# A change to a kernel

A Trainium2 kernel in raw Bass. Each change is traced through the code before it is run; then its result is given, and at the end why.

## The inputs

From the reference program:

~~~python
kernel_name = 'mk_decoder_postln_d1_seqx_r4_b943f8'
~~~

The reference program's inputs, by name, type and shape:

~~~text
x: float32 [32, 128, 256]
ctx_1024: float32 [32, 128, 256]
L0_attn_Wq: float32 [256, 256]
L0_attn_bq: float32 [256]
L0_attn_Wk: float32 [256, 256]
L0_attn_bk: float32 [256]
L0_attn_Wv: float32 [256, 256]
L0_attn_bv: float32 [256]
L0_attn_Wo: float32 [256, 256]
L0_attn_bo: float32 [256]
L0_attn_orf: float32 [64, 16]
L0_xattn_Wk: float32 [16, 16]
L0_xattn_Wq: float32 [16, 16]
L0_xattn_Wv: float32 [16, 16]
L0_ffn_w_gate: float32 [1024, 256]
L0_ffn_w_up: float32 [1024, 256]
L0_ffn_w_down: float32 [256, 1024]
~~~

## The kernel

This version passes the check below. Parts that the changes do not touch are left out, as marked.

~~~python
from contextlib import ExitStack
import concourse.bass as bass
from concourse import mybir
F32 = mybir.dt.float32
F16 = mybir.dt.float16
BF16 = mybir.dt.bfloat16
ACT = mybir.ActivationFunctionType
ALU = mybir.AluOpType
AX = mybir.AxisListType.X
P = 128
H = 16
D = 256
DK = D // H
M = 64
F = 1024
PAIRS = H // 2
# ... lines 17 to 25 left out
def decoder_kernel(nc: bass.Bass, x, ctx_in, Wq, bq, Wk, bk, Wv, bv, Wo, bo, orf,
# ... lines 27 to 29 left out
    with ExitStack() as stack:
        def sb(name, shape, dt=F32):
            return stack.enter_context(nc.sbuf_tensor(name, shape, dt))
        def bank(name):
            return stack.enter_context(nc.psum_tensor(name, [P, 512], F32))
        def sem(name):
            return stack.enter_context(nc.semaphore(name))
        idf = sb("idf", [P, P])
        idh = sb("idh", [P, P], F16)
# ... lines 39 to 42 left out
        kvmask = sb("kvmask", [P, PAIRS, 2, DV])
# ... lines 44 to 49 left out
        wq_hi = sb("wq_hi", [P, 2, 3 * D], F16)
        wq_lo = sb("wq_lo", [P, 2, 3 * D], F16)
# ... lines 52 to 54 left out
        orfp = sb("orfp", [P, 2, M], F16)
        gblk = sb("gblk", [P, 8, DK])
        wvp = sb("wvp", [P, 2, DK], F16)
# ... lines 58 to 69 left out
        orf_hi = sb("orf_hi", [96, 2, M], F16)
        xw_ld = sb("xw_ld", [DK, 3, DK])
        xwq_rep = sb("xwq_rep", [DK, 8, DK])
        xwv_rep = sb("xwv_rep", [DK, 8, DK])
        wv_hi = sb("wv_hi", [P, DK], F16)
        wv_lo = sb("wv_lo", [P, DK], F16)
        wv_a = sb("wv_a", [P, 2, DK])
        wv_b = sb("wv_b", [P, 2, DK])
        ffn_ld = sb("ffn_ld", [P, 3, 2048])
        ffn_q = sb("ffn_q", [P, 3, 2048], BF16)
        ffn_t = sb("ffn_t", [P, 2048])
        wsum = sb("wsum", [P, 3])
        xs = sb("xs", [P, 2, D])
        xr = sb("xr", [P, 2, D])
        xpk = sb("xpk", [P, 2, D], F16)
        xT = sb("xT", [P, 4, P], F16)
        qk = sb("qk", [P, 2 * H, DK])
        vv = sb("vv", [P, 2, H, 32])
        qk2 = sb("qk2", [P, 2 * H, DK])
        qk2h = sb("qk2h", [P, 2 * H, DK // 2])
        nrm = sb("nrm", [P, H, 2])
        pkA = sb("pkA", [P, H, 4, 32], F16)
        pkAT = sb("pkAT", [P, H, P], F16)
        phq = sb("phq", [P, 2, PAIRS, P])
        phk = sb("phk", [P, H, M + 1])
        vsum = sb("vsum", [P, 4])
        kvT = sb("kvT", [P, 4, M])
        kvm = sb("kvm", [P, PAIRS, 2, DV])
        rden = sb("rden", [P, H])
        att = sb("att", [P, H, DK])
        attT = sb("attT", [P, 2, P])
        xb = sb("xb", [P, 2, D])
        x1 = sb("x1", [P, 2, D])
        cs = sb("cs", [P, 2, D])
# ... lines 104 to 110 stand in the diff
        pT = sb("pT", [P, 2, 2, 4, P])
        oxT = sb("oxT", [P, 4, P])
        rsum = sb("rsum", [P, H])
        ox = sb("ox", [P, H, DK])
        x2 = sb("x2", [P, 2, D])
        amax = sb("amax", [P, 1])
        acl = sb("acl", [P, 1])
        arec = sb("arec", [P, 1])
        aq = sb("aq", [P, 1])
        sgate = sb("sgate", [P, 2])
        sprod = sb("sprod", [P, 2])
        xm = sb("xm", [P, 2, D])
        xq = sb("xq", [P, 2, D], BF16)
        xqT = sb("xqT", [P, 2, P], BF16)
        th = sb("th", [P, 2, 512])
        g1 = sb("g1", [P, 2, 512])
        hh = sb("hh", [P, 2, 512])
        hmax2 = sb("hmax2", [P, 2])
        hmax = sb("hmax", [P, 1])
        hcl = sb("hcl", [P, 1])
        hrec = sb("hrec", [P, 1])
        hqs = sb("hqs", [P, 2])
        sdown = sb("sdown", [P, 2])
        hm = sb("hm", [P, 2, 512])
        hq = sb("hq", [P, 2, 512], BF16)
        hqT = sb("hqT", [P, 8, P], BF16)
        ot = sb("ot", [P, 2, D])
        y = [sb(f"y{n}", [P, 2, D]) for n in "123"]
        st = [sb(f"st{n}", [P, 6]) for n in "123"]
        mv = [sb(f"mv{n}", [P, 2, 2]) for n in "123"]
        ve = [sb(f"ve{n}", [P, 1]) for n in "123"]
        rs = [sb(f"rs{n}", [P, 1]) for n in "123"]
        nm = [sb(f"nm{n}", [P, 1]) for n in "123"]
        nmr = [sb(f"nmr{n}", [P, 1]) for n in "123"]
        pb = [bank(f"bank{i}") for i in range(8)]
        at_s0a = pb[0][:, :]
        at_g0 = pb[0][:, :]
        at_u1 = pb[0][:, :]
        at_st0a = pb[0][:, :]
        at_phk1 = pb[1][:, :]
        at_s1b = pb[1][:, :]
        at_mT = pb[1][:, 0:64]
        at_st1b = pb[1][:, :]
        at_s0b = pb[2][:, :]
# ... lines 155 to 157 left out
        at_xq = pb[3][:, 0:128]
        at_phq0 = pb[3][:, :]
        at_vh = pb[3][:, 0:256]
        at_v = pb[3][:, 0:256]
        at_st1a = pb[3][:, :]
        at_s1a = pb[4][:, :]
        at_u0 = pb[4][:, :]
        at_kv = pb[4][:, 0:256]
        at_num = pb[4][:, 0:H * DV]
        at_pv = pb[5][:, :]
        at_ox = pb[5][:, :]
        at_kvT = pb[5][:, 0:4 * (M + 1)]
        at_t = pb[5][:, 0:256]
        at_phq1 = pb[6][:, :]
        at_aT = pb[6][:, 0:256]
        at_dn = pb[6][:, 0:256]
        at_xT = pb[6][:, 0:256]
        at_qk = pb[7][:, :]
        at_x1T = pb[7][:, 0:256]
        at_st0b = pb[7][:, :]
        prep_bank = (pb[0], pb[2])
        qk_pairs = qk[:, :, :].rearrange("p (c h) d -> p c (h d)", h=2)
        w_in, orf_in, xw_in, b_in = (sem(n) for n in ("w_in", "orf_in", "xw_in", "b_in"))
        ffn_in = [sem(f"ffn_in{n}") for n in range(3)]
        ids, masks, zeroed = sem("ids"), sem("masks"), sem("zeroed")
        wsums, wmeans, scales, ternary, ffn_ps, ffn_out = (
            sem(n) for n in ("wsums", "wmeans", "scales", "ternary", "ffn_ps", "ffn_out"))
        rep, prep, prep_ps, prep_ev = sem("rep"), sem("prep"), sem("prep_ps"), sem("prep_ev")
        x_in, r_in, c_in, stored = ([sem(f"{n}{i}") for i in range(2)] for n in ("x_in", "r_in", "c_in", "stored"))
        done = {name: sem("s_" + name) for name in (
            "xhi xlo xb xTp xT qkm vm qk v sq nf nr nhi nlo hi lo phq0 phq1 ephq0 ephq1 phk0 phk1 ephk0 "
            "ephk1 kvs vsm kve kvp kvm nump rd at aTp aT wo ad1 y1 rs1 x1 chi clo vhp vh x1Tp x1T tm "
            "thi tlo s0 s1 m0 m1 mTp mT st0 st1 p0 p1 pv0 pv1 oxT oxp rx oxn ya2 y2 rs2 x2 am ac ar sg "
            "qnt xqf xqTp xqT g0 u0 g1 u1 th0 th1 gl0 hu0 hh0 gl1 hu1 hh1 hx hc hr sd hs hm0 hm1 hq0 "
# ... lines 192 to 198 stand in the diff
        def wait(eng, name, t, off=0):
            v = t + off + 1
            if isinstance(v, int):
                v = min(v, TILES)
            if not isinstance(v, int) or v > 0:
                eng.wait_ge(done[name], v)
        def wait_ahead(eng, t, *producers):
            counts = [t + off + 1 for _, off in producers]
            counts = [v if isinstance(v, int) else eng.to_reg(v) for v in counts]
            eng.wait_ge(ids, 3)
            for (name, _), v in zip(producers, counts):
                if not isinstance(v, int) or v > 0:
                    eng.wait_ge(done[name], v)
        def landed(eng, semaphores, t, par):
            eng.wait_ge(semaphores[par], t * 8 - par * 8 + 16)
        def go(step, i, par, lag):
            t = i - lag
            if not isinstance(t, int) or 0 <= t < TILES:
                step(t, (par + lag) % 2)
        def run(eng, iteration, lags=LAGS, first=FIRST, between={}):
            for i in range(first):
                iteration(i, i % 2)
                for prepare in between.get(i, ()):
                    prepare()
            with eng.Fori(first, TILES - 1, 2) as i:
                iteration(i, 0)
                iteration(i + 1, 1)
            for i in range(TILES, TILES + lags):
                iteration(i, i % 2)
        block = stack.enter_context(nc.Block())
        @block.sync
        def _(sp):
            for n, w in enumerate((Wq, Wk, Wv, Wo)):
                sp.dma_start(wld[:, n, :, :], w.rearrange("(o p) i -> p o i", p=P)).then_inc(w_in, 16)
            for n, b in enumerate((bq, bk, bv)):
                sp.dma_start(bqkv[:, n * D:(n + 1) * D],
                             b.rearrange("(a n) -> a n", a=1).to_broadcast([P, D])).then_inc(b_in, 16)
            sp.dma_start(bob[:, :], bo.rearrange("(a n) -> a n", a=1).to_broadcast([P, D])).then_inc(b_in, 16)
            def load_x(t, par):
                wait(sp, "xlo", t, -2)
                sp.dma_start(xs[:, par, :], x[t]).then_inc(x_in[par], 16)
            def load_r(t, par):
                wait(sp, "xb", t, -2)
                sp.dma_start(xr[:, par, :], x[t]).then_inc(r_in[par], 16)
            def load_c(t, par):
                wait(sp, "clo", t, -2)
                sp.dma_start(cs[:, par, :], ctx_in[t]).then_inc(c_in[par], 16)
            def store(t, par):
                wait(sp, "ot", t)
                sp.dma_start(out[t], ot[:, par, :]).then_inc(stored[par], 16)
            def transpose(o, i, name, par):
                sp.dma_start_transpose(o, i).then_inc(moved[name][par], 16)
            def qT(t, par):
                wait_ahead(sp, t, ("phq0", -1))
                transpose(pkAT[:, 0:PAIRS, :], pkA[:, 0:PAIRS, :, :].rearrange("p c r d -> p (c r d)"), "qT", par)
            def kT(t, par):
                wait_ahead(sp, t, ("lo", 0), ("nlo", 0), ("phk1", -1))
                transpose(pkAT[:, PAIRS:H, :], pkA[:, PAIRS:H, :, :].rearrange("p c r d -> p (c r d)"), "kT", par)
            def cT_(t, par):
# ... lines 258 to 265 stand in the diff
            def iteration(i, par):
                go(load_c, i, par, 4)
                go(load_x, i, par, 0)
                go(cT_, i, par, 5)
# ... lines 270 to 275 stand in the diff
            run(sp, iteration)
            for par in range(2):
                sp.wait_ge(stored[par], 16 * TILES // 2)
        @block.gpsimd
        def _(pool):
            g = nc.gpsimd
            eye = dict(compare_op=ALU.not_equal, fill=1.0, base=0, pattern=[[-1, P]], channel_multiplier=1)
            for m in (idf, idh, idb):
                g.memset(m[:, :], 0.0).then_inc(zeroed, 1)
            g.memset(mask8[:, :], 1.0).then_inc(zeroed, 1)
            g.memset(kvmask[:, :, :, :], 1.0).then_inc(zeroed, 1)
            g.memset(pkT[:, :, :, :], 0.0).then_inc(zeroed, 1)
            g.memset(pkC[:, :, :, :], 0.0).then_inc(zeroed, 1)
            g.memset(ctxv[:, :, :, :], 0.0).then_inc(zeroed, 1)
            g.memset(negm[:, :, :], 0.0).then_inc(zeroed, 1)
            g.memset(epsc[:, :], PHI_EPS).then_inc(zeroed, 1)
            g.memset(onesf[:, :], 1.0).then_inc(zeroed, 1)
            g.memset(mhalf[:, :], -0.5).then_inc(zeroed, 1)
            g.memset(mone[:, :], -1.0).then_inc(zeroed, 1)
            g.memset(lneps[:, :], LN_EPS).then_inc(zeroed, 1)
            g.memset(nmagic[:, :], -MAGIC).then_inc(zeroed, 1)
            g.memset(pkA[:, :, :, :], 0.0).then_inc(zeroed, 1)
            g.memset(phk[:, :, M:M + 1], PHI_EPS).then_inc(zeroed, 1)
            g.memset(vv[:, :, :, :], 0.0).then_inc(zeroed, 1)
            pool.wait_ge(zeroed, 18)
            for m in (idf, idh, idb):
                g.affine_select(out=m[:, :], in_=m[:, :], **eye).then_inc(ids, 1)
            g.memset(ctxv[:, :, :, DK:DV], 1.0).then_inc(masks, 1)
            g.memset(vv[:, :, :, DK:DV], 1.0).then_inc(masks, 1)
            g.affine_select(out=mask8[:, :], in_=mask8[:, :], compare_op=ALU.is_ge, fill=0.0, base=0,
# ... lines 306 to 321 stand in the diff
                wait(pool, "xTp", t, -1)
                g.tensor_tensor(xpk[:, 0, :], xs[:, par, :], onesf[:, 0:1].to_broadcast([P, D]),
                                ALU.mult).then_inc(done["xhi"], 1)
            def xlo(t, par):
                wait(pool, "xhi", t)
                g.tensor_tensor(xpk[:, 1, :], xs[:, par, :], xpk[:, 0, :], ALU.subtract).then_inc(done["xlo"], 1)
            def xb_(t, par):
                landed(pool, r_in, t, par)
                g.tensor_tensor(xb[:, par, :], xr[:, par, :], bob[:, :], ALU.add).then_inc(done["xb"], 1)
            def nf(t, par):
                wait(pool, "sq", t)
                g.tensor_tensor(qk2h[:, :, :], qk2[:, :, 0:DK // 2], qk2[:, :, DK // 2:DK], ALU.add).then_inc(
                    done["nf"], 1)
            def lo(t, par):
                wait(pool, "hi", t)
                g.tensor_tensor(pkA[:, :, 1, :], qk_pairs, pkA[:, :, 0, :], ALU.subtract).then_inc(done["lo"], 1)
            def ya2(t, par):
                wait(pool, "oxn", t)
                g.tensor_tensor(y[1][:, par, :], ox[:, :, :].rearrange("p h d -> p (h d)"), x1[:, par, :],
                                ALU.add).then_inc(done["ya2"], 1)
            def rstd(n, t, par):
                g.tensor_tensor(ve[n - 1][:, :], mv[n - 1][:, par, 1:2], lneps[:, :], ALU.add).then_inc(
                    done[f"ve{n}"], 1)
                g.tensor_tensor(nm[n - 1][:, :], mv[n - 1][:, par, 0:1], mone[:, :], ALU.mult).then_inc(
                    done[f"nm{n}"], 1)
                wait(pool, f"ve{n}", t)
                g.tensor_tensor(rs[n - 1][:, :], ve[n - 1][:, :], mhalf[:, :], ALU.pow).then_inc(done[f"pw{n}"], 1)
                wait(pool, f"nm{n}", t)
                wait(pool, f"pw{n}", t)
                g.tensor_tensor(nmr[n - 1][:, :], nm[n - 1][:, :], rs[n - 1][:, :], ALU.mult).then_inc(
                    done[f"rs{n}"], 1)
            def rs1(t, par):
                wait(pool, "y1", t)
                rstd(1, t, par)
            def rs2(t, par):
# ... lines 357 to 362 left out
            def chi(t, par):
                landed(pool, c_in, t, par)
                wait_moved(pool, "cT", t, par, -1)
                c3 = cs[:, par, :].rearrange("p (h d) -> p h d", h=H)
                g.tensor_tensor(pkC[:, :, 0:2, :], c3.unsqueeze(2).to_broadcast([P, H, 2, DK]),
                                onesf[:, 0:1].unsqueeze(2).unsqueeze(3).to_broadcast([P, H, 2, DK]),
                                ALU.mult).then_inc(done["chi"], 1)
            def clo(t, par):
                wait(pool, "chi", t)
                c3 = cs[:, par, :].rearrange("p (h d) -> p h d", h=H)
                g.tensor_tensor(pkC[:, :, 3, :], c3, pkC[:, :, 0, :], ALU.subtract).then_inc(done["clo"], 1)
            def xqf(t, par):
                wait(pool, "qnt", t)
                g.tensor_tensor(xq[:, par, :], xm[:, par, :], nmagic[:, :].to_broadcast([P, D]),
                                ALU.add).then_inc(done["xqf"], 1)
            def hq0(t, par):
                wait(pool, "hm0", t)
                g.tensor_tensor(hq[:, 0, :], hm[:, 0, :], nmagic[:, :].to_broadcast([P, 512]),
                                ALU.add).then_inc(done["hq0"], 1)
            def hq1(t, par):
                wait(pool, "hm1", t)
                g.tensor_tensor(hq[:, 1, :], hm[:, 1, :], nmagic[:, :].to_broadcast([P, 512]),
                                ALU.add).then_inc(done["hq1"], 1)
            def iteration(i, par):
# ... lines 387 to 399 left out
                go(clo, i, par, 4)
            run(pool, iteration)
        @block.scalar
        def _(act):
            sc = nc.scalar
# ... lines 405 to 413 left out
            def copy(o, i, name, scale=1.0):
                sc.activation(o, i, ACT.Copy, scale=scale).then_inc(done[name], 1)
            for n in range(4):
                act.wait_ge(prep_ps, n + 1)
                src = pb[n][:, :].rearrange("p (c o) -> p c o", c=2)
                if n < 3:
                    sc.activation(wq_hi[:, :, n * D:(n + 1) * D], src, ACT.Copy, scale=WSCALE).then_inc(prep_ev, 1)
                else:
                    sc.activation(woT[:, :, :], src, ACT.Copy).then_inc(prep_ev, 1)
            def evacuate_ffn(halves):
                for n in halves:
                    act.wait_ge(ffn_ps, n + 1)
                    src = prep_bank[n % 2][:, :].bitcast(BF16)
                    if n < 4:
                        sc.activation((gateT, upT)[n // 2][:, n % 2, :], src, ACT.Copy).then_inc(ffn_out, 1)
                    else:
                        k = 4 * (n - 4)
                        sc.activation(downT[:, k:k + 4, :], src.rearrange("p (c o) -> p c o", c=4),
                                      ACT.Copy).then_inc(ffn_out, 1)
# ... lines 433 to 436 left out
            def xT_(t, par):
                wait(act, "xTp", t)
                copy(xT[:, :, :], at_xT.bitcast(F16).rearrange("p (c t) -> p c t", c=4), "xT")
            def sq(t, par):
                wait(act, "qk", t)
                sc.activation(qk2[:, :, :], qk[:, :, :], ACT.Square).then_inc(done["sq"], 1)
            def hi(t, par):
                wait_moved(act, "qT", t, par, -1)
                wait_moved(act, "kT", t, par, -1)
                copy(pkA[:, :, 0:3:2, :], qk_pairs.unsqueeze(2).to_broadcast([P, H, 2, 32]), "hi")
            def layernorm_apply(n, par, o, name):
                sc.activation(o, y[n - 1][:, par, :], ACT.Identity, bias=nmr[n - 1][:, :],
# ... lines 449 to 454 left out
                wait(act, "rs2", t)
                wait(act, "ad3", t, -2)
                layernorm_apply(2, par, x2[:, par, :], "x2")
            def ot_(t, par):
                wait(act, "rs3", t)
                if not isinstance(t, int) or t >= 2:
                    landed(act, stored, t - 2, par)
                layernorm_apply(3, par, ot[:, par, :], "ot")
            def features(o, i, name, parts=4):
                sc.activation(o, i.rearrange("p (c t) -> p c t", c=parts), ACT.Exp, scale=0.5).then_inc(done[name], 1)
            def ephq0(t, par):
                wait(act, "phq0", t)
                features(phq[:, par, 0:4, :], at_phq0, "ephq0")
            def ephq1(t, par):
                wait(act, "phq1", t)
                features(phq[:, par, 4:8, :], at_phq1, "ephq1")
            def ephk0(t, par):
                wait(act, "phk0", t)
                features(phk[:, 0:PAIRS, 0:M], at_phk0, "ephk0", PAIRS)
            def ephk1(t, par):
                wait(act, "phk1", t)
                features(phk[:, PAIRS:H, 0:M], at_phk1, "ephk1", PAIRS)
            def aT(t, par):
                wait(act, "aTp", t)
                copy(attT[:, :, :], at_aT.rearrange("p (c t) -> p c t", c=2), "aT")
            def x1T_(t, par):
                wait(act, "x1Tp", t)
                copy(x1T[:, :, :], at_x1T.rearrange("p (c t) -> p c t", c=2), "x1T")
            def thi(t, par):
                wait(act, "tm", t)
                copy(pkT[:, :, 0:4:3, :],
                     at_t.rearrange("p (h d) -> p h d", h=H).unsqueeze(2).to_broadcast([P, H, 2, DK]), "thi")
            def vh(t, par):
                wait(act, "vhp", t)
# ... lines 489 to 499 stand in the diff
                              scale=0.25).then_inc(done[name], 1)
            def p0(t, par):
                wait(act, "st0", t)
                softmax_exp(0, at_st0a, at_st0b, "p0")
            def p1(t, par):
                wait(act, "st1", t)
                softmax_exp(1, at_st1a, at_st1b, "p1")
            def oxT_(t, par):
                wait(act, "pv1", t)
                copy(oxT[:, :, :], at_pv.rearrange("p (c t) -> p c t", c=4), "oxT")
            def xqT_(t, par):
                wait(act, "xqTp", t)
                copy(xqT[:, :, :], at_xq.bitcast(BF16).rearrange("p (c t) -> p c t", c=2), "xqT")
            def th0(t, par):
                wait(act, "g0", t)
                wait(act, "sg", t)
                sc.activation(th[:, 0, :], at_g0, ACT.Tanh, scale=sgate[:, par:par + 1]).then_inc(done["th0"], 1)
            def th1(t, par):
                wait(act, "g1", t)
                sc.activation(th[:, 1, :], at_g1, ACT.Tanh, scale=sgate[:, par:par + 1]).then_inc(done["th1"], 1)
            def hm0(t, par):
                sc.activation(hm[:, 0, :], hh[:, 0, :], ACT.Copy, bias=MAGIC,
                              scale=hqs[:, par:par + 1]).then_inc(done["hm0"], 1)
            def hm1(t, par):
                wait(act, "hs", t)
                sc.activation(hm[:, 1, :], hh[:, 1, :], ACT.Copy, bias=MAGIC,
                              scale=hqs[:, par:par + 1]).then_inc(done["hm1"], 1)
            def iteration(i, par):
                go(hi, i, par, 2)
                go(hm1, i, par, 9)
                go(ephk0, i, par, 3)
                go(hm0, i, par, 9)
                go(oxT_, i, par, 7)
                go(ephk1, i, par, 3)
                go(xqT_, i, par, 8)
                go(ephq1, i, par, 3)
                go(th0, i, par, 8)
                go(ephq0, i, par, 3)
                go(x1_, i, par, 5)
                go(th1, i, par, 8)
                go(aT, i, par, 4)
                go(vh, i, par, 6)
                go(x1T_, i, par, 5)
                go(mT, i, par, 6)
                go(sq, i, par, 1)
                go(thi, i, par, 5)
                go(ot_, i, par, 10)
                go(x2_, i, par, 7)
                go(p0, i, par, 6)
                go(p1, i, par, 6)
                go(xT_, i, par, 0)
            run(act, iteration, between={1: (evacuate_gate,), 2: (evacuate_rest,)})
        @block.vector
        def _(dve):
            v = nc.vector
            dve.wait_ge(orf_in, 16)
            v.tensor_copy(orf_rep[:, :, :], orf_ld[:, :].unsqueeze(1).to_broadcast([M, 6, DK])).then_inc(rep, 1)
# ... lines 557 to 563 stand in the diff
            dve.wait_ge(prep, 2)
            for n in range(3):
                dve.wait_ge(prep_ev, n + 1)
                cols = slice(n * D, (n + 1) * D)
                v.scalar_tensor_tensor(wq_lo[:, :, cols], pb[n][:, :].rearrange("p (c o) -> p c o", c=2), WSCALE,
                                       wq_hi[:, :, cols], ALU.mult, ALU.subtract).then_inc(rep, 1)
            dve.wait_ge(prep_ps, 5)
            v.tensor_tensor(orf_blk[:, :, :], pb[4][0:96, 0:M].unsqueeze(1).to_broadcast([96, 2, M]),
                            mask2[0:96, :].unsqueeze(2).to_broadcast([96, 2, M]), ALU.mult).then_inc(prep, 1)
            dve.wait_ge(prep, 3)
            v.tensor_copy(orf_hi[:, :, :], orf_blk[:, :, :]).then_inc(prep, 1)
            v.tensor_copy(orfp[0:64, :, :], orf_blk[0:64, :, :]).then_inc(prep, 1)
            dve.wait_ge(prep, 5)
            v.tensor_tensor(orfp[64:96, :, :], orf_blk[64:96, :, :], orf_hi[64:96, :, :],
                            ALU.subtract).then_inc(prep, 1)
            v.tensor_scalar(orfp[96:P, :, :], mask2[96:P, :].unsqueeze(2).to_broadcast([32, 2, M]), -0.25, None,
                            ALU.mult).then_inc(prep, 1)
            v.tensor_tensor(gblk[:, :, :], pb[4][:, 64:64 + DK].unsqueeze(1).to_broadcast([P, 8, DK]),
                            mask8[:, :].unsqueeze(2).to_broadcast([P, 8, DK]), ALU.mult).then_inc(prep, 1)
            wvT = pb[4][:, 96:96 + DK]
            v.tensor_scalar(wv_hi[:, :], wvT, WSCALE, None, ALU.mult).then_inc(prep, 1)
            dve.wait_ge(prep, 9)
            v.scalar_tensor_tensor(wv_lo[:, :], wvT, WSCALE, wv_hi[:, :], ALU.mult, ALU.subtract).then_inc(prep, 1)
            dve.wait_ge(prep, 10)
            v.tensor_tensor(wv_a[:, :, :], wv_hi[:, :].unsqueeze(1).to_broadcast([P, 2, DK]),
                            maskhi[:, :].unsqueeze(2).to_broadcast([P, 2, DK]), ALU.mult).then_inc(prep, 1)
            v.tensor_tensor(wv_b[:, :, :], wv_lo[:, :].unsqueeze(1).to_broadcast([P, 2, DK]),
                            mask8[:, 1:8:4].unsqueeze(2).to_broadcast([P, 2, DK]), ALU.mult).then_inc(prep, 1)
            dve.wait_ge(prep, 12)
            v.tensor_tensor(wvp[:, :, :], wv_a[:, :, :], wv_b[:, :, :], ALU.add).then_inc(prep, 1)
            for n in range(3):
                dve.wait_ge(ffn_in[n], 16)
                v.tensor_reduce(wsum[:, n:n + 1], ffn_ld[:, n, :], AX, ALU.add,
                                apply_absolute_value=True).then_inc(wsums, 1)
            def ffn_scales():
# ... lines 599 to 629 left out
            def v_(t, par):
                wait(dve, "vm", t)
                v.scalar_tensor_tensor(vv[:, par, :, 0:DK], at_v.rearrange("p (h d) -> p h d", h=H), 1.0 / WSCALE,
                                       bqkv[:, 2 * D:3 * D].rearrange("p (h d) -> p h d", h=H),
# ... lines 634 to 639 left out
            def nhi(t, par):
                wait_moved(dve, "qT", t, par, -1)
                wait_moved(dve, "kT", t, par, -1)
# ... lines 643 to 651 left out
            def kve(t, par):
                wait(dve, "vsm", t)
                v.tensor_tensor(kvT[:, :, :], at_k[:, :, 0:M], vsum[:, :].unsqueeze(2).to_broadcast([P, 4, M]),
                                ALU.add).then_inc(done["kve"], 1)
            def kvm_(t, par):
                wait(dve, "kvp", t)
                v.tensor_tensor(kvm[:, :, :, :],
                                at_kv.rearrange("p (c e) -> p c e", e=32)[:, :, 0:DV].unsqueeze(2).to_broadcast(
                                    [P, PAIRS, 2, DV]), kvmask[:, :, :, :], ALU.mult).then_inc(done["kvm"], 1)
            heads = at_num.rearrange("p (h d) -> p h d", h=H)
# ... lines 662 to 664 left out
            def at(t, par):
                wait(dve, "rd", t)
                v.tensor_tensor(att[:, :, :], heads[:, :, 0:DK],
                                rden[:, :].unsqueeze(2).to_broadcast([P, H, DK]), ALU.mult).then_inc(done["at"], 1)
# ... lines 669 to 684 left out
            def tlo(t, par):
                wait(dve, "thi", t)
                v.tensor_tensor(pkT[:, :, 1, :], at_t.rearrange("p (h d) -> p h d", h=H), pkT[:, :, 0, :],
                                ALU.subtract).then_inc(done["tlo"], 1)
# ... lines 689 to 693 left out
            def m0(t, par):
                wait(dve, "s0", t)
                maxima(0, at_s0a, at_s0b, "m0")
            def m1(t, par):
                wait(dve, "s1", t)
                maxima(1, at_s1a, at_s1b, "m1")
            o4 = at_ox.rearrange("p (h d) -> p h d", h=H)
# ... lines 701 to 703 left out
            def oxn(t, par):
                wait(dve, "rx", t)
                v.tensor_tensor(ox[:, :, :], o4[:, :, 0:DK],
                                rsum[:, :].unsqueeze(2).to_broadcast([P, H, DK]), ALU.mult).then_inc(done["oxn"], 1)
# ... lines 708 to 775 left out
            def iteration(i, par):
# ... lines 777 to 796 left out
                go(v_, i, par, 1)
                go(kvm_, i, par, 3)
                go(ad3, i, par, 9)
                go(tlo, i, par, 5)
                go(hh1, i, par, 8)
                go(ad1, i, par, 4)
                go(hx, i, par, 8)
                go(am, i, par, 7)
                go(hc, i, par, 8)
                go(nr, i, par, 1)
                go(ac, i, par, 7)
                go(hr, i, par, 8)
                go(nhi, i, par, 1)
                go(ar, i, par, 7)
                go(hs, i, par, 8)
                go(qnt, i, par, 7)
            run(dve, iteration, between={0: (quantise_gate,), 1: (quantise_rest,)})
        @block.tensor
        def _(pe):
            T = nc.tensor
            pe.wait_ge(ids, 3)
            pe.wait_ge(w_in, 64)
            for n in range(4):
                for c in range(2):
                    for o in range(2):
                        last = T.transpose(pb[n][:, c * D + o * P:c * D + (o + 1) * P],
                                           wld[:, n, o, c * P:(c + 1) * P], idf[:, :])
                last.then_inc(prep_ps, 1)
            pe.wait_ge(rep, 3)
            T.transpose(pb[4][0:96, 0:M], orf_rep[:, :, :].rearrange("m r d -> m (r d)"), idf[0:M, 0:M])
            T.matmul(pb[4][:, 64:64 + DK], xwq_rep[:, :, :].rearrange("e r d -> e (r d)"), xw_ld[:, 1, :],
                     start=True, stop=True)
            T.transpose(pb[4][:, 96:96 + DK], xwv_rep[:, :, :].rearrange("e r d -> e (r d)"),
                        idf[0:DK, 0:DK]).then_inc(prep_ps, 1)
# ... lines 831 to 837 stand in the diff
            def transpose_ffn(halves):
                for n in halves:
                    pe.wait_ge(ternary, 3 * (n // 2) + 3)
                    if n >= 2:
                        pe.wait_ge(ffn_out, n - 1)
                    dst = prep_bank[n % 2][:, :].bitcast(BF16)
                    for k in range(8):
                        if n < 4:
                            src = ffn_q[:, n // 2, k * D + (n % 2) * P:k * D + (n % 2 + 1) * P]
                        else:
                            src = ffn_q[:, 2, (k % 2) * F + (4 * (n - 4) + k // 2) * P:
                                        (k % 2) * F + (4 * (n - 4) + k // 2 + 1) * P]
                        last = T.transpose(dst[:, k * P:(k + 1) * P], src, idb[:, :])
                    last.then_inc(ffn_ps, 1)
            def transpose_gate():
                transpose_ffn((0, 1))
            def transpose_rest():
                transpose_ffn((2, 3, 4, 5))
                pe.wait_ge(ffn_out, 6)
            orf_pair = orfp[:, :, :].rearrange("p h m -> p (h m)")
            def xTp(t, par):
                wait(pe, "xlo", t)
                wait(pe, "ad3", t, -9)
                dst = at_xT.bitcast(F16)
                for k in range(4):
                    last = T.transpose(dst[:, k * P:(k + 1) * P], xpk[:, k // 2, (k % 2) * P:(k % 2 + 1) * P],
                                       idh[:, :])
                last.then_inc(done["xTp"], 1)
            def project(o, cols, name):
                n = 0
                for c in range(2):
                    for part, w in ((0, wq_hi), (0, wq_lo), (1, wq_hi)):
                        last = T.matmul(o, xT[:, 2 * part + c, :], w[:, c, cols], start=(n == 0), stop=(n == 5))
                        n += 1
# ... lines 872 to 880 left out
            def features_q(o, n, name):
                T.matmul(o, orf_pair, pkAT[:, 4 * n:4 * n + 4, :].rearrange("p c t -> p (c t)"),
                         start=True, stop=True).then_inc(done[name], 1)
            def features_k(o, n, name):
                for k in range(4):
                    last = T.matmul(o[:, k * P:(k + 1) * P], pkAT[:, PAIRS + 4 * n + k, :], orf_pair,
# ... lines 887 to 891 left out
            def phq1(t, par):
                wait_moved(pe, "qT", t, par)
                wait(pe, "xT", t, 2)
                features_q(at_phq1, 1, "phq1")
            def phk0(t, par):
                wait_moved(pe, "kT", t, par)
# ... lines 898 to 902 left out
            def kvs(t, par):
                wait(pe, "ephk1", t)
                wait(pe, "oxn", t, -4)
                for h in range(H):
                    j, q = (h // 2) % 4, 2 * (h // 8) + h % 2
                    last = T.matmul(at_kvT[32 * j:32 * j + 32, q * (M + 1):(q + 1) * (M + 1)], vv[:, par, h, :],
                                    phk[:, h, :], start=True, stop=True)
                last.then_inc(done["kvs"], 1)
            def kvp(t, par):
                wait(pe, "kve", t)
                wait(pe, "hu0", t, -5)
                for k in range(2):
                    last = T.transpose(at_kv[:, k * P:(k + 1) * P],
                                       kvT[:, 2 * k:2 * k + 2, :].rearrange("p q m -> p (q m)"), idf[:, :])
                last.then_inc(done["kvp"], 1)
            def nump(t, par):
                wait(pe, "kvm", t)
                T.matmul(at_num, epsc[:, :], kvm[:, :, :, :].rearrange("p c h d -> p (c h d)"), start=True, stop=False)
                for k in range(PAIRS):
                    last = T.matmul(at_num[:, 2 * DV * k:2 * DV * (k + 1)], phq[:, par, k, :],
                                    kvm[:, k, :, :].rearrange("p h d -> p (h d)"), start=False, stop=(k == PAIRS - 1))
                last.then_inc(done["nump"], 1)
            def aTp(t, par):
                wait(pe, "at", t)
                wait(pe, "ephq1", t, 1)
                av = att[:, :, :].rearrange("p h d -> p (h d)")
                for k in range(2):
                    last = T.transpose(at_aT[:, k * P:(k + 1) * P], av[:, k * P:(k + 1) * P], idf[:, :])
                last.then_inc(done["aTp"], 1)
            def wo(t, par):
                wait(pe, "aT", t)
                wait(pe, "gl1", t, -4)
                for k in range(2):
                    last = T.matmul(at_wo, attT[:, k, :], woT[:, k, :], start=(k == 0), stop=(k == 1))
                last.then_inc(done["wo"], 1)
            def x1Tp(t, par):
                wait(pe, "x1", t)
                wait(pe, "qk", t, 4)
                for k in range(2):
                    last = T.transpose(at_x1T[:, k * P:(k + 1) * P], x1[:, par, k * P:(k + 1) * P], idf[:, :])
                last.then_inc(done["x1Tp"], 1)
            def tm(t, par):
                wait(pe, "x1T", t)
                wait(pe, "kve", t, 2)
                for k in range(2):
                    last = T.matmul(at_t[:, k * P:(k + 1) * P], x1T[:, k, :],
                                    gblk[:, :, :].rearrange("p b d -> p (b d)"), start=True, stop=True)
                last.then_inc(done["tm"], 1)
            def vhp(t, par):
                wait(pe, "ephq0", t, 3)
                for k in range(PAIRS):
                    last = T.matmul(at_vh[:, 32 * k:32 * k + 32], cT[:, par, k, :],
                                    wvp[:, :, :].rearrange("p j e -> p (j e)"), start=True, stop=True)
                last.then_inc(done["vhp"], 1)
            def s0(t, par):
                wait_moved(pe, "tT", t, par)
# ... lines 959 to 975 stand in the diff
                wait(pe, "m1", t)
# ... lines 977 to 995 stand in the diff
                for k in range(4):
                    for odd in range(2):
                        h = 8 * grp + 2 * k + odd
                        j, q = h % 4, h // 4
                        last = T.matmul(at_pv[32 * j:32 * j + 32, q * P:(q + 1) * P], ctxv[:, par, h, :],
                                        pT[:, grp, odd, k, :], start=True, stop=True)
                last.then_inc(done[name], 1)
            def pv0(t, par):
                wait(pe, "p0", t)
                wait(pe, "tlo", t, 1)
                weigh(0, par, "pv0")
            def pv1(t, par):
                wait(pe, "p1", t)
                wait(pe, "pv0", t)
                weigh(1, par, "pv1")
            def oxp(t, par):
                wait(pe, "oxT", t)
                for q in range(4):
                    last = T.transpose(at_ox[:, q * P:(q + 1) * P], oxT[:, q, :], idf[:, :])
                last.then_inc(done["oxp"], 1)
            def xqTp(t, par):
                wait(pe, "xqf", t)
                wait(pe, "ephk0", t, 5)
                dst = at_xq.bitcast(BF16)
                for k in range(2):
                    last = T.transpose(dst[:, k * P:(k + 1) * P], xq[:, par, k * P:(k + 1) * P], idb[:, :])
                last.then_inc(done["xqTp"], 1)
            def inner(o, w, n, name):
                for k in range(2):
                    last = T.matmul(o, xqT[:, k, :], w[:, k, 512 * n:512 * n + 512], start=(k == 0), stop=(k == 1))
                last.then_inc(done[name], 1)
            def g0(t, par):
                wait(pe, "xqT", t)
                wait(pe, "m0", t, 2)
# ... lines 1030 to 1038 left out
            def dn(t, par):
                wait_moved(pe, "hqT", t, par)
                wait(pe, "aT", t, 5)
                for k in range(8):
                    last = T.matmul(at_dn, hqT[:, k, :], downT[:, k, :], start=(k == 0), stop=(k == 7))
                last.then_inc(done["dn"], 1)
            def iteration(i, par):
# ... lines 1046 to 1072 left out
                go(st1, i, par, 6)
# ... lines 1074 to 1093 left out
~~~

## The check

Each version is built for the chip and then run in the instruction-level simulator with its race detector on. The run must end, and the outputs must be finite and agree with the reference within bounds. A version can fail by a data race, a semaphore race, a deadlock, NaN or inf, wrong values, a read of memory that it has not written, or a refusal by the build. The simulator fills memory that was never written with NaN and refuses most reads of bytes that still belong to an earlier tile.

## Change 1, to the kernel above

~~~diff
--- before.py
+++ after.py
@@ -104,7 +104,8 @@
         x1T = sb("x1T", [P, 2, P])
         pkT = sb("pkT", [P, H, 4, DK], F16)
         pkC = sb("pkC", [P, H, 4, DK], F16)
-        tT = sb("tT", [P, PAIRS, P], F16)
+        tT = sb("tT", [P, 2, PAIRS, P], F16)
+        nmT = sb("nmT", [P, P], F16)
         cT = sb("cT", [P, 2, PAIRS, P], F16)
         ctxv = sb("ctxv", [P, 2, H, 32])
         negm = sb("negm", [P, 2, 64], F16)
@@ -192,7 +193,7 @@
             "hq1 dn ad3 y3 rs3 ot "
             "stats1 stats2 stats3 ve1 ve2 ve3 nm1 nm2 nm3 pw1 pw2 pw3"
         ).split()}
-        moved = {name: [sem(f"s_{name}{i}") for i in range(2)] for name in ("qT", "kT", "cT", "tT", "hqT")}
+        moved = {name: [sem(f"s_{name}{i}") for i in range(2)] for name in ("qT", "kT", "cT", "tT", "hqT", "row")}
         def wait_moved(eng, name, t, par, off=0):
             if not isinstance(t, int) or t + off >= 0:
                 eng.wait_ge(moved[name][(par + off) % 2], (t + off - (par + off) % 2) * 8 + 16)
@@ -258,8 +259,13 @@
                 wait_ahead(sp, t, ("clo", 0))
                 transpose(cT[:, par, :, :], pkC[:, :, :, :].rearrange("p h r d -> p (h r d)"), "cT", par)
             def tT_(t, par):
-                wait_ahead(sp, t, ("tlo", 0), ("st1", -1))
-                transpose(tT[:, :, :], pkT[:, :, :, :].rearrange("p h r d -> p (h r d)"), "tT", par)
+                wait_ahead(sp, t, ("tlo", 0), ("st1", -2))
+                transpose(tT[:, par, :, :], pkT[:, :, :, :].rearrange("p h r d -> p (h r d)"), "tT", par)
+            def row(t, par):
+                wait(sp, "mT", t)
+                sp.dma_start(tT[32:P:64, par, :, :],
+                             nmT[:, :].rearrange("(e q) t -> e q t", e=2)[:, 32:32 + PAIRS, :]).then_inc(
+                                 moved["row"][par], 16)
             def hqT_(t, par):
                 wait_ahead(sp, t, ("hq0", 0))
                 transpose(hqT[:, :, :], hq[:, :, :].rearrange("p n f -> p (n f)"), "hqT", par)
@@ -270,6 +276,7 @@
                 go(kT, i, par, 2)
                 go(hqT_, i, par, 9)
                 go(qT, i, par, 2)
+                go(row, i, par, 6)
                 go(tT_, i, par, 5)
                 go(load_r, i, par, 3)
                 go(store, i, par, 10)
@@ -306,16 +313,13 @@
                             pattern=[[-DK, 8]], channel_multiplier=1).then_inc(masks, 1)
             g.affine_select(out=kvmask[:, :, :, :], in_=kvmask[:, :, :, :], compare_op=ALU.is_ge, fill=0.0, base=0,
                             pattern=[[0, PAIRS], [-64, 2], [0, DV]], channel_multiplier=1).then_inc(masks, 1)
-            for par in range(2):
-                hot = pkC[:, par:H:2, 2, :]
-                g.affine_select(out=hot, in_=hot, compare_op=ALU.not_equal, fill=1.0, base=0,
-                                pattern=[[1, PAIRS], [-1, DK]], channel_multiplier=0).then_inc(masks, 1)
-            pool.wait_ge(masks, 6)
+            g.memset(pkC[:, :, 2, 0:1], 1.0).then_inc(masks, 1)
+            pool.wait_ge(masks, 5)
             g.affine_select(out=mask8[:, :], in_=mask8[:, :], compare_op=ALU.is_ge, fill=0.0, base=DK - 1,
                             pattern=[[DK, 8]], channel_multiplier=-1).then_inc(masks, 1)
             g.affine_select(out=kvmask[:, :, :, :], in_=kvmask[:, :, :, :], compare_op=ALU.is_ge, fill=0.0, base=63,
                             pattern=[[0, PAIRS], [64, 2], [0, DV]], channel_multiplier=-1).then_inc(masks, 1)
-            pool.wait_ge(masks, 8)
+            pool.wait_ge(masks, 7)
             pool.wait_ge(b_in, 64)
             def xhi(t, par):
                 landed(pool, x_in, t, par)
@@ -489,11 +493,8 @@
                 copy(ctxv[:, par, :, 0:DK], at_vh.rearrange("p (h d) -> p h d", h=H), "vh", 1.0 / WSCALE)
             def mT(t, par):
                 wait(act, "mTp", t)
-                for p in (0, 64):
-                    last = sc.activation(tT[p + 32:p + 48, :, :],
-                                         at_mT.bitcast(F16)[p + 32:p + 48, :].unsqueeze(1).to_broadcast(
-                                             [DK, PAIRS, P]), ACT.Copy)
-                last.then_inc(done["mT"], 1)
+                wait_moved(act, "row", t, par, -1)
+                copy(nmT[:, :], at_mT.bitcast(F16), "mT")
             def softmax_exp(grp, even, odd, name):
                 sc.activation(pT[:, grp, 0, :, :], even.rearrange("p (c t) -> p c t", c=4), ACT.Exp, scale=0.25)
                 sc.activation(pT[:, grp, 1, :, :], odd.rearrange("p (c t) -> p c t", c=4), ACT.Exp,
@@ -557,7 +558,7 @@
             dve.wait_ge(xw_in, 48)
             v.tensor_copy(xwq_rep[:, :, :], xw_ld[:, 0, :].unsqueeze(1).to_broadcast([DK, 8, DK])).then_inc(rep, 1)
             v.tensor_copy(xwv_rep[:, :, :], xw_ld[:, 2, :].unsqueeze(1).to_broadcast([DK, 8, DK])).then_inc(rep, 1)
-            dve.wait_ge(masks, 8)
+            dve.wait_ge(masks, 7)
             v.tensor_reduce(mask2[:, :], mask8[:, :].rearrange("p (s h) -> p h s", h=2), AX, ALU.add).then_inc(prep, 1)
             v.tensor_reduce(maskhi[:, :], mask8[:, :].rearrange("p (j s) -> p j s", j=2)[:, :, 0:4:3], AX,
                             ALU.add).then_inc(prep, 1)
@@ -831,7 +832,7 @@
             pe.wait_ge(prep_ev, 4)
             pe.wait_ge(prep, 13)
             pe.wait_ge(rep, 6)
-            pe.wait_ge(masks, 8)
+            pe.wait_ge(masks, 7)
             def ffn_means():
                 pe.wait_ge(wsums, 3)
                 T.matmul(prep_bank[0][:, 0:3], onesf[:, :], wsum[:, :], start=True, stop=True).then_inc(wmeans, 1)
@@ -959,17 +960,17 @@
                 wait_moved(pe, "cT", t, par)
                 wait(pe, "ad1", t, 1)
                 for k in range(4):
-                    T.matmul(at_s0a[:, k * P:(k + 1) * P], tT[0:64, k, :], cT[0:64, par, k, :], start=True, stop=True)
-                    last = T.matmul(at_s0b[:, k * P:(k + 1) * P], tT[64:128, k, :], cT[64:128, par, k, :],
+                    T.matmul(at_s0a[:, k * P:(k + 1) * P], tT[0:64, par, k, :], cT[0:64, par, k, :], start=True, stop=True)
+                    last = T.matmul(at_s0b[:, k * P:(k + 1) * P], tT[64:128, par, k, :], cT[64:128, par, k, :],
                                     start=True, stop=True)
                 last.then_inc(done["s0"], 1)
             def s1(t, par):
                 wait(pe, "ephk1", t, 3)
                 wait(pe, "at", t, 2)
                 for k in range(4):
-                    T.matmul(at_s1a[:, k * P:(k + 1) * P], tT[0:64, 4 + k, :], cT[0:64, par, 4 + k, :],
+                    T.matmul(at_s1a[:, k * P:(k + 1) * P], tT[0:64, par, 4 + k, :], cT[0:64, par, 4 + k, :],
                              start=True, stop=True)
-                    last = T.matmul(at_s1b[:, k * P:(k + 1) * P], tT[64:128, 4 + k, :], cT[64:128, par, 4 + k, :],
+                    last = T.matmul(at_s1b[:, k * P:(k + 1) * P], tT[64:128, par, 4 + k, :], cT[64:128, par, 4 + k, :],
                                     start=True, stop=True)
                 last.then_inc(done["s1"], 1)
             def mTp(t, par):
@@ -977,19 +978,19 @@
                 T.transpose(at_mT.bitcast(F16), negm[:, :, :].rearrange("p e h -> p (e h)"),
                             idh[:, :]).then_inc(done["mTp"], 1)
             def st0(t, par):
-                wait(pe, "mT", t)
+                wait_moved(pe, "row", t, par)
                 wait(pe, "hu1", t, -2)
                 for k in range(4):
-                    T.matmul(at_st0a[:, k * P:(k + 1) * P], cT[0:64, par, k, :], tT[0:64, k, :], start=True, stop=True)
-                    last = T.matmul(at_st0b[:, k * P:(k + 1) * P], cT[64:128, par, k, :], tT[64:128, k, :],
+                    T.matmul(at_st0a[:, k * P:(k + 1) * P], cT[0:64, par, k, :], tT[0:64, par, k, :], start=True, stop=True)
+                    last = T.matmul(at_st0b[:, k * P:(k + 1) * P], cT[64:128, par, k, :], tT[64:128, par, k, :],
                                     start=True, stop=True)
                 last.then_inc(done["st0"], 1)
             def st1(t, par):
                 wait(pe, "v", t, 5)
                 for k in range(4):
-                    T.matmul(at_st1a[:, k * P:(k + 1) * P], cT[0:64, par, 4 + k, :], tT[0:64, 4 + k, :],
+                    T.matmul(at_st1a[:, k * P:(k + 1) * P], cT[0:64, par, 4 + k, :], tT[0:64, par, 4 + k, :],
                              start=True, stop=True)
-                    last = T.matmul(at_st1b[:, k * P:(k + 1) * P], cT[64:128, par, 4 + k, :], tT[64:128, 4 + k, :],
+                    last = T.matmul(at_st1b[:, k * P:(k + 1) * P], cT[64:128, par, 4 + k, :], tT[64:128, par, 4 + k, :],
                                     start=True, stop=True)
                 last.then_inc(done["st1"], 1)
             def weigh(grp, par, name):
~~~

### Trace

1. The diff, hunk by hunk.
 - `tT` becomes `[P, 2, PAIRS, P]` F16, and a new `nmT` is `[P, P]` F16.
 - `moved` gains a `row` pair of semaphores.
 - `tT_` writes `tT[:, par]`, and its `st1` wait goes from -1 to -2. A new `row` DMA copies from `nmT` into partitions 32 and 96 of `tT`.
 - The SP iteration gains `go(row, i, par, 6)` before `tT_`.
 - The setup replaces two one-hot `affine_select` calls on `pkC` with one memset of `pkC[:, :, 2, 0:1]`. The mask counts go 6 to 5 and 8 to 7.
 - `mT` becomes one ACT copy of `at_mT` (bank 1) to `nmT`, with a wait on `row`.
 - The DVE and PE mask waits become 7.
 - `s0`, `s1`, `st0` and `st1` index `tT` by `par`. `st0` waits on `row` instead of `mT`.

2. Space and semaphores. `tT` grows from 8·128·2 = 2048 to 4096 bytes, and `nmT` adds 256, so growth is 2304 bytes per partition. The total cannot be formed, as several allocations are left out. The `done` list has 114 names, the other printed semaphores are 28, and `moved` is now 12. That is 154 of the 256 on the core, of which some are reserved.

3. Mask counts. After `zeroed` reaches 18, the increments are ctxv 1, vv 2, mask8 3, kvmask 4 and the `pkC` memset 5, so `wait_ge(masks, 5)` needs all of them. Two more selects give 7, which is what Pool, DVE and PE wait for. The removed selects took two increments and the memset gives one, so 8 - 1 = 7 agrees.

4. Does the arithmetic stay the same? A transposed pair has partition (h%2)·64 + r·16 + d, so r = 2 is at 32..47 and 96..111. Formerly the pattern `[[1, PAIRS], [-1, DK]]` put a one at d = c, which picked row 32+c of the transposed maxima. Now cT has its one at d = 0, partitions 32 and 96, for each c. `tT[32:P:64, par, c, :]` should receive `nmT[64e + 32 + c]`. With h = 2c + e this is the same number for each head. Rows 33..47 of cT are zero, since `pkC` was zeroed and `chi` and `clo` write only r = 0, 1 and 3. The product is equivalent if the DMA moves those rows.

5. Does `s0` see a zero in row 32? The transpose for t rewrites all of `tT[:, par]` from `pkT`, whose r = 2 columns were set to zero and which `thi` (0:4:3) and `tlo` (1) never touch. An old `row(t-2)` value is overwritten. `row(t)` follows `mT(t)`, which follows `mTp(t)`, `m1(t)`, `s1(t)`. Both raw score groups have therefore read the slot before the row lands.

6. Slot reuse. `tT_(2)` writes slot 0 and waits for `st1` at 2-2+1 = 1, so `st1(0)` has finished. Values for t = 0 and 1 are -1 and 0, and they are skipped. `row(0)` is finished as well, because `st0(0)` waited for it; the Trainium skill's tensor engine page says that MATMULs complete in program order. The exact place of `st0` in the PE iteration is left out, but `st1` already relied on `st0`'s wait for `mT`. The last tile behaves the same way.

7. Semaphore values. `row(0)` brings `row[0]` to 16 and `row(2)` to 32; `st0(2)` waits for (2-0)·8+16 = 32. `st0(1)` waits for `row[1]` at (1-1)·8+16 = 16. `mT(1)` waits for `row[0]` at 16, and `mT(2)` for `row[1]` at (1-1)·8+16 = 16. `mT(0)` skips. `nmT` is thus neither overwritten before `row(t-1)` has read it nor read before `mT(t)`. Two transfers on one `row` semaphore do not overlap, since `row(t+2)` follows `mT(t+2)`, and with it `row(t+1)`, `mT(t+1)` and `row(t)`.

8. `pkT` reuse after the looser `tT_` wait: can `thi(t+1)` overwrite `pkT` while `tT_(t)` reads it? In one ACT iteration `mT` at lag 6 precedes `thi` at lag 5. `mT(t)` still follows `s0(t)`, which waited on `moved["tT"]`, so this closes through the retained `mTp` wait.

9. Bank 1. `mT` now reads all four quadrants rather than partitions 32..47 and 96..111. `mTp` wrote all 128. `st1b` is the next use printed, and `st0`'s wait on `row` is after `mT`, so PE cannot write the bank under the ACT read. ACT may read PSUM in F16, and 64 fp32 columns make 128 halves. `negm` was zeroed, so the extra rows are finite.

10. Does the SP queue close a cycle? In iteration i, `row(i-6)` is behind `kT(i-2)` and `qT(i-2)`, which wait for `phk1(i-3)` and `phq0(i-3)`. Now `st0(i-6)` on PE depends on them. The ACT iteration puts `ephk1(i-3)` and `ephq0(i-3)` ahead of `mT(i-6)`, and the old `st0` already waited for `mT`. Those PE steps must therefore already be ahead of `st0`. `hqT_(i-9)` needs `hq0`, fed by `hm0`, which also stands ahead of `mT`. Behind `row` come `tT_(i-5)`, `load_r(i-3)` and `store(i-10)`; `tT_` formerly waited for `st1(i-6)`, itself later than `mT(i-6)`. No new cycle shows. The Pool and PE orders are partly left out.

11. The operands of `row`. The destination is partitions 32 and 96, then 8 blocks of 128 elements within the row. The source is `nmT` as `e q t` sliced `[:, 32:40, :]`: dim 0 steps 64 partitions, and dim 1 steps one partition. Shapes are both [2, 8, 128] F16, so no cast. In flat indexing the source stays in bounds, at partitions 32..39 and 96..103.

12. Is that source addressed as written? The Trainium skill's DMA page says an SBUF-side pattern whose non-leading dim steps whole partitions builds and runs, yet on silicon the later step moves inside one partition's row. There, q = 1 would leave `nmT`'s 256-byte row and fetch the tensor behind it, and the maxima for pairs 1..7 would be foreign bytes. The page describes measured chip behaviour. The check here is a build plus an instruction-level simulator, and whether that simulator follows the flat pattern or the chip's reading is not shown. This place stays open.

13. Plain DMAs beside the transposes on SP: the DMA page says a transpose next to ordinary DMAs needs nothing.

14. Weighing. Counts, slots, bank 1, `pkT` reuse and queue order close on printed lines. The riskiest new access is the read of `nmT[:, 32:40]` through a second partition dim. It is ordered by `wait(sp, "mT", t)` and in bounds as an access pattern. If the simulator keeps the flat meaning, the values equal the old ones; if it models the chip, wrong values or a foreign read follow. The forecast leans narrowly to a pass in simulation, with this DMA as the main doubt.

Verdict before the run: it passes the check (chance of passing: 57 in 100).

### Result

The version was refused by the build.

~~~text
AssertionError: Cannot rearrange SBTensorHandle or PSumTensorHandle across different partitions
  line 221, in run: iteration(i, i % 2)
  line 279, in iteration: go(row, i, par, 6)
  line 218, in go: step(t, (par + lag) % 2)
  line 267, in row: nmT[:, :].rearrange("(e q) t -> e q t", e=2)[:, 32:32 + PAIRS, :]).then_inc(
~~~

## Trying a fix

The assertion is raised for `nmT[:, :].rearrange("(e q) t -> e q t", e=2)` in `row`, added by the change. It splits the partition dim into `e` and `q`, which step 64 partitions and one, and the build admits no such view. Step 12 doubted this source on the chip. A repair must name partitions in dim 0 only: for pair c, rows 32+c and 96+c go to rows 32 and 96 of block c, eight DMAs in all. `row` then rises by 128 a tile, so `wait_moved` must count 128. Every wait for it takes the full 128.

The trace also missed `cT`. `cT_(t)` overwrites the slot that `st1(t-2)` reads, and the only printed order was `tT_(t-1)` waiting for `st1(t-2)`, one SP iteration earlier. The change's -2 drops that, so `cT_` needs its own wait.

~~~diff
--- before.py
+++ after.py
@@ -197,5 +197,6 @@
         def wait_moved(eng, name, t, par, off=0):
             if not isinstance(t, int) or t + off >= 0:
-                eng.wait_ge(moved[name][(par + off) % 2], (t + off - (par + off) % 2) * 8 + 16)
+                each = 64 if name == "row" else 8
+                eng.wait_ge(moved[name][(par + off) % 2], (t + off - (par + off) % 2) * each + 2 * each)
         def wait(eng, name, t, off=0):
             v = t + off + 1
@@ -257,4 +258,5 @@
                 transpose(pkAT[:, PAIRS:H, :], pkA[:, PAIRS:H, :, :].rearrange("p c r d -> p (c r d)"), "kT", par)
             def cT_(t, par):
+                wait(sp, "st1", t, -2)
                 wait_ahead(sp, t, ("clo", 0))
                 transpose(cT[:, par, :, :], pkC[:, :, :, :].rearrange("p h r d -> p (h r d)"), "cT", par)
@@ -264,7 +266,6 @@
             def row(t, par):
                 wait(sp, "mT", t)
-                sp.dma_start(tT[32:P:64, par, :, :],
-                             nmT[:, :].rearrange("(e q) t -> e q t", e=2)[:, 32:32 + PAIRS, :]).then_inc(
-                                 moved["row"][par], 16)
+                for c in range(PAIRS):
+                    sp.dma_start(tT[32:P:64, par, c, :], nmT[32 + c:P:64, :]).then_inc(moved["row"][par], 16)
             def hqT_(t, par):
                 wait_ahead(sp, t, ("hq0", 0))
~~~

Both sides of each DMA are [2, 128] with only dim 0 stepping partitions, so the refusal should go. `row[0]` is 128 after tile 0 and 256 after tile 2, which the waits give. The wait in `cT_` stands one SP iteration after the place where `tT_` once made it, so it should close no cycle. What remains is eight DMAs sharing one semaphore, the higher counts, and orders that rest on left-out lines. A pass is likely. Chance of passing: 77 in 100.

The patched version passed the check.

The run confirms that the build accepts the eight slices of dim 0 per tile and that the counts of 128 per tile hold in the check; the patched version was not run on a chip. The patch cures the fault. It gives up the single `row` DMA for eight. The wait in `cT_` was not tested alone, so the race it guards against is argued, not shown.

## Why change 1 failed

The deciding rule comes from the message: a `rearrange` of an `SBTensorHandle` or `PSumTensorHandle`, as the tensors of this raw Bass kernel are, may not split or merge its partition axis. The Trainium skill's SBUF page agrees for compute operands (partitions come from dim 0 alone), and its DMA page warns of the same for an SBUF-side pattern. Before the change, `mT` kept to this rule: it named partitions by slices of dim 0, `tT[p + 32:p + 48, :, :]`, and spread each of those rows over the pairs with a broadcast along the free dimensions.

On a chip. The build refuses this version, so no program exists and nothing reaches a chip.

The trace in hindsight. Step 12 reached the right expression but asked only how the simulator would address it: "This place stays open". It assumed that the line builds, taking "builds and runs" for every way of writing such a pattern. Every other printed SBUF or PSUM `rearrange` keeps the partition axis alone in front. Splits such as `"(o p) i -> p o i"` stand only on DRAM tensors. Step 11 compared shapes and dtype and never asked whether the split was allowed.

Step 6 tested slot reuse for `tT` only. The old `("st1", -1)` in `tT_` also covered `cT`, through the order of the SP queue. With -2, `tT_(t-1)` waits for `tlo(t-1)` and `st1(t-3)`, and `row(t-2)` waits for `mT(t-2)`; neither wait names `st1(t-2)`. `cT_(t)` may then overwrite the slot that `st1(t-2)` still reads. This is a possible data race: it was not run, and parts of the PE and Pool orders are left out. If PE issues `tm(t-1)`, which `tlo(t-1)` needs, after `st1(t-2)`, the wait for `tlo(t-1)` still gives the order. The patched version adds `wait(sp, "st1", t, -2)` to `cT_`. Step 14's statement that the slots close is therefore not supported for `cT`.

To carry over. When a new SBUF access uses `rearrange`, check that the partition axis is neither split nor merged. When a wait is loosened because one buffer was doubled, list every other buffer that the old wait protected through later instructions on the same queue.
